# A change to a kernel

A Trainium2 kernel in raw Bass. Each change is traced through the code before it is run; then its result is given, and at the end why.

## The inputs

From the reference program:

~~~python
kernel_name = 'mk_gps_d2_gnn_r16_1be55d'
~~~

The reference program's inputs, by name, type and shape:

~~~text
x: float32 [625, 768]
src: int32 [10000]
dst: int32 [10000]
edge_type_8: int32 [10000]
L0_gnn_W1: float32 [8, 768, 768]
L0_gnn_root1: float32 [768, 768]
L0_gnn_b1: float32 [768]
L0_gnn_W2: float32 [8, 768, 768]
L0_gnn_root2: float32 [768, 768]
L0_gnn_b2: float32 [768]
L0_mix_W_qkv: float32 [768, 2304]
L0_mix_b_qkv: float32 [2304]
L0_mix_W_proj: float32 [768, 768]
L0_mix_b_proj: float32 [768]
L0_mix_random_features: float32 [256, 64]
L0_ffn_Wg: float32 [768, 8]
L0_ffn_bg: float32 [8]
L0_ffn_W1: float32 [8, 768, 192]
L0_ffn_b1: float32 [8, 192]
L0_ffn_W2: float32 [8, 192, 384]
L0_ffn_b2: float32 [8, 384]
L0_ffn_W3: float32 [8, 384, 768]
L0_ffn_b3: float32 [8, 768]
L1_gnn_W1: float32 [768, 1024]
L1_gnn_a_src1: float32 [4, 256]
L1_gnn_a_dst1: float32 [4, 256]
L1_gnn_b1: float32 [1024]
L1_gnn_g1: float32 [1024]
L1_gnn_be1: float32 [1024]
L1_gnn_Wr1: float32 [768, 1024]
L1_gnn_br1: float32 [1024]
L1_gnn_W2: float32 [1024, 768]
L1_gnn_a_src2: float32 [1, 768]
L1_gnn_a_dst2: float32 [1, 768]
L1_gnn_b2: float32 [768]
L1_gnn_g2: float32 [768]
L1_gnn_be2: float32 [768]
L1_gnn_Wr2: float32 [1024, 768]
L1_gnn_br2: float32 [768]
L1_mix_w_qkv: float32 [768, 2304]
L1_mix_w_proj: float32 [768, 768]
L1_mix_ln_in_g: float32 [768]
L1_mix_ln_in_b: float32 [768]
L1_mix_ln_out_g: float32 [768]
L1_mix_ln_out_b: float32 [768]
L1_ffn_router_w: float32 [768, 8]
L1_ffn_router_b: float32 [8]
L1_ffn_w1: float32 [8, 768, 1152]
L1_ffn_b1: float32 [8, 1152]
L1_ffn_w2: float32 [8, 1152, 768]
L1_ffn_b2: float32 [8, 768]
~~~

## The kernel

This version passes the check below. Parts that the changes do not touch are left out, as marked.

~~~python
from contextlib import ExitStack
import concourse.bass as bass
from concourse import mybir
F32 = mybir.dt.float32
F32R = mybir.dt.float32r
I32 = mybir.dt.int32
I16 = mybir.dt.int16
U16 = mybir.dt.uint16
U32 = mybir.dt.uint32
BF16 = mybir.dt.bfloat16
ALU = mybir.AluOpType
ACT = mybir.ActivationFunctionType
AX = mybir.AxisListType
ds = bass.ds
P = 128
# ... lines 16 to 21 left out
EDGES = 10000
EDGE_ROWS = 125
EDGE_COLS = EDGES // EDGE_ROWS
RELS = 8
DIM = 768
KD = DIM // P
# ... lines 28 to 33 left out
GROUPS = RELS * TILES
# ... lines 35 to 38 left out
SLOT = P
HOTS = 4
SLOTS = -(-((EDGES + GROUPS * (SLOT - 1)) // SLOT) // HOTS) * HOTS
assert HOTS % 2 == 0 and CHUNKS <= SLOTS
# ... lines 43 to 79 left out
        self.eng, self.sem, self.before, self.n = eng, sem, 0, 0
# ... lines 81 to 87 left out
        self.before, self.n = self.start + per * i, 0
    def leave(self, times):
        assert self.n == self.per, (self.n, self.per)
        self.before, self.n = self.start + self.per * times, 0
def build(nc, a, out):
    with ExitStack() as ctx:
# ... lines 94 to 97 left out
        def sem(name):
            return ctx.enter_context(nc.semaphore(name))
# ... lines 100 to 107 left out
        sorted_dram = dram("edges_sorted", (P * SLOTS, 1), I32)
        slot_rows_dram = dram("slot_rows", (XSLOTS * SLOT_ROWS, DIM), F32)
        slot_out_dram = [dram(f"slot_out{n}", (XSLOTS * SLOT_ROWS, DIM), F32) for n in range(2)]
# ... lines 111 to 113 left out
        X = keep("x_rows", [P, TILES, DIM], F32)
# ... lines 115 to 127 left out
        ident = keep("ident", [P, P], F32)
# ... lines 129 to 136 left out
        bias_rows = keep("bias_rows", [P, 2, DIM], F32)
        bias_row = [bias_rows[:, s, :] for s in range(2)]
        stage = [bias_rows[:, k // 2, k % 2 * WCOL:(k % 2 + 1) * WCOL] for k in range(STAGES)]
        ps = ctx.enter_context(nc.psum_tensor("banks", [P, 8, BANK], F32))
        graph = ExitStack()
        gr, _ = allocator(graph)
        srcl_f = gr("srcl_f", [P, SLOTS], F32)
        dst_f = gr("dst_f", [P, SLOTS], F32)
        dst_iota = gr("dst_iota", [P, COLS], I16)
        slot_group = gr("slot_group", [1, SLOTS], I32)
# ... lines 147 to 150 left out
        qk_bias = er("qk_bias", [P, 2 * KD], F32)
        sorted_sb = er("sorted_sb", [P, SLOTS], I32)
        part_i = er("part_i", [P, SLOTS], I32)
        zero_row = er("zero_row", [P, DIM], F32)
        pos_i = er("pos_i", [EDGE_ROWS, EDGE_COLS], I32)
        code_i = er("code_i", [EDGE_ROWS, EDGE_COLS], I32)
        with ExitStack() as here:
            srt, _ = allocator(here)
            XN = srt("xn_rows", [P, TILES, DIM], F32)
        with ExitStack() as here:
# ... lines 161 to 167 left out
            with ExitStack() as sorting:
                srt, _ = allocator(sorting)
                onehot_g = srt("onehot_g", [EDGE_ROWS, GROUPS, EDGE_COLS], F32)
                restart = srt("restart", [EDGE_ROWS, GROUPS, EDGE_COLS], F32)
                rank = srt("rank", [EDGE_ROWS, GROUPS, EDGE_COLS], F32)
                src_i = srt("src_i", [EDGE_ROWS, EDGE_COLS], I32)
                dst_i = srt("dst_i", [EDGE_ROWS, EDGE_COLS], I32)
                typ_i = srt("typ_i", [EDGE_ROWS, EDGE_COLS], I32)
                tile_i = srt("tile_i", [EDGE_ROWS, EDGE_COLS], I32)
                low_i = srt("low_i", [EDGE_ROWS, EDGE_COLS], I32)
                sub_i = srt("sub_i", [EDGE_ROWS, EDGE_COLS], I32)
                spot_i = srt("spot_i", [EDGE_ROWS, EDGE_COLS], I32)
                group_f = srt("group_f", [EDGE_ROWS, EDGE_COLS], F32)
                pos_f = srt("pos_f", [EDGE_ROWS, EDGE_COLS], F32)
# ... lines 182 to 194 left out
                group_of = srt("group_of", [EDGE_ROWS, 1], F32)
                fill_i = srt("fill_i", [P, SLOTS], I32)
# ... lines 197 to 210 left out
        ACC = rg("acc_rows", [P, TILES, DIM], F32)
# ... lines 212 to 225 left out
        XN1 = wide[:, :, 0:DIM]
        count = lt("count", [P, TILES, COLS], U16)
        absent = lt("absent", [P, TILES, COLS], BF16)
        with ExitStack() as here:
            ma, _ = allocator(here)
            Q, K, V = [ma(n, [P, TILES, DIM], F32) for n in ("q_rows", "k_rows", "v_rows")]
            XM = Q
            out_gain, out_shift, square = [ma(n, [P, DIM], F32) for n in ("out_gain", "out_shift", "square")]
# ... lines 234 to 256 left out
        with ExitStack() as here:
# ... lines 258 to 260 left out
            XL2 = [g22("xl2", [P, TILES, DIM])]
            a_row2 = [g2(f"a_row2_{k}", [P, DIM], F32) for k in range(2)]
            diag = [bias_row[0][:, 0:COLS], g_e[1]]
        late.close()
        with ExitStack() as here:
# ... lines 266 to 316 left out
            combT = scoresT
            gate_raw = fe("gate_raw", [P, KD, EXPERTS], F32)
            with ExitStack() as first:
                XE = allocator(first)[0]("xe_rows", [P, TILES, DIM], F32)
                out_b = allocator(first)[0]("out_b", [EXPERTS, DIM], F32)
            h_rows = fe("h_rows", [P, HID1], F32)
            slot_in = [fe(f"slot_in{s}", [P, DIM], F32) for s in range(2)]
            hT = fe2("hT", [P, HC1, P])
            y_rows = bias_row
            mixer_in = fe("mixer_in", [P, 2, DIM], F32)
            in_gain, in_shift = [mixer_in[:, k, :] for k in range(2)]
        raw_ready = sems("raw_ready", 2)
        hi_ready = sem("hi_ready")
        unit_ready = sem("unit_ready")
        unit_used = sem("unit_used")
        x_in, edges_in, rf_in = sem("x_in"), sem("edges_in"), sem("rf_in")
        bias_in = sem("bias_in")
        pad_zero, consts, masks = sem("pad_zero"), sem("consts"), sem("masks")
        vec_order = sem("vec_order")
        ln_var = sem("ln_var")
        ln_std = sem("ln_std")
        rows_ready = sem("rows_ready")
        tr_full = sem("tr_full")
        tr_hi = sem("tr_hi")
        tr_done = sem("tr_done")
        prod_full = sem("prod_full")
        prod_used = sem("prod_used")
        sort_row = sem("sort_row")
        group_ready, group_full, rf_lo = sem("group_ready"), sem("group_full"), sem("rf_lo")
        sort_sum = sem("sort_sum")
        pos_ready = sem("pos_ready")
        filled = sem("filled")
        scattered = sem("scattered")
        sorted_in = sem("sorted_in")
        rf_full, rf_hi = sem("rf_full"), sem("rf_hi")
        A_full, A_hi, A_done = sem("mixA_full"), sem("mixA_hi"), sem("mixA_done")
        B_full, B_hi, B_done = sem("mixB_full"), sem("mixB_hi"), sem("mixB_done")
        v_hi, v_lo = sem("v_hi"), sem("v_lo")
        C_full, C_hi, C_done = sem("mixC_full"), sem("mixC_hi"), sem("mixC_done")
        adj_zero = sem("adj_zero")
        dst_ready = sem("dst_ready")
        hot = sem("hot")
        apart_ready = sem("apart_ready")
        hot_b = sem("hot_b")
        slot_full = sem("slot_full")
        slot_done = sem("slot_done")
        a_ready = sem("a_ready")
        part_full, part_hi, part_lo = sem("part_full"), sem("part_hi"), sem("part_lo")
        back_hi = sem("back_hi")
        part_out = sems("part_out", STAGES)
        part_in = sems("part_in", BACKS)
        cnt_ready = sem("cnt_ready")
        agg_full, agg_used = sem("agg_full"), sem("agg_used")
        ends = {e: sem(f"{e}_end") for e in ("pe", "act", "vec")}
        gate_in = sem("gate_in")
        gate_split = sem("gate_split")
        gate_full = sem("gate_full")
        scoresT_ready = sem("scoresT_ready")
        gate_arg = sem("gate_arg")
        gate_exp = sem("gate_exp")
        comb_ready = sem("comb_ready")
        comb_full = sem("comb_full")
        combT_ready = sem("combT_ready")
# ... lines 380 to 433 left out
        U_SKIP = [U_XL[0] + GHEADS, U_XL[1] + DIM // GCOL]
        LAYERS = [[(KD, P, HID0), (HC0, HP0, HID0B), (HB0, P, DIM)], [(KD, P, HID1), (HC1, P, DIM)]]
# ... lines 436 to 474 left out
        RF_BANK, SORT_BANK, GROUP_BANK = 7, 1, 4
        assert SLOTS <= EDGE_ROWS
# ... lines 477 to 481 left out
        PR_FFN = [4 * SET, PR_SKIP[1] + DIM // GCOL * TILES]
# ... lines 483 to 489 left out
        GAT = [(GHEADS, 1, KD), (1, DIM // GCOL, GAT1 // P)]
        SKIPS = DIM // GCOL * TILES
# ... lines 492 to 502 left out
        def slots_beside(n):
            return range(n * SLOTS // CHUNKS, (n + 1) * SLOTS // CHUNKS)
# ... lines 505 to 508 left out
        def mm3(pe, dst, s, m, start, stop, after=None):
# ... lines 510 to 554 left out
        def _(sp):
            def load(u, src):
                if not (isinstance(u.n, int) and u.n < 2):
                    sp.wait_ge(unit_ready, u.n - 1)
                rows, k, n = src.shape
                dst = raw[u.slot][0:rows, 0:k * n].rearrange("p (k n) -> p k n", k=k)
                sp.dma_start(dst, src).then_inc(raw_ready[u.slot], 16)
            def store():
                for t in range(FULL):
                    sp.wait_ge(rows_done, t + 1)
                    sp.dma_start(out[t * P:(t + 1) * P, :], X[:, t, :]).then_inc(stored, 16)
                sp.wait_ge(rows_done, TILES)
                for rows in EVEN_ROWS:
                    sp.dma_start(out[FULL * P + rows.start:FULL * P + rows.stop, :], X[rows, FULL, :]).then_inc(stored, 16)
                sp.wait_ge(stored, 16 * (FULL + len(EVEN_ROWS)))
            for t, n in ((src_i, "src"), (dst_i, "dst"), (typ_i, "edge_type_8")):
                sp.dma_start(t[:, :], a[n].rearrange("(p c) -> p c", p=EDGE_ROWS)).then_inc(edges_in, 16)
            x = a["x"]
            sp.dma_start(X[:, 0:FULL, :], x[0:FULL * P, :].rearrange("(t p) d -> p t d", p=P)).then_inc(x_in, 16)
            sp.wait_ge(pad_zero, 1)
            for rows in EVEN_ROWS:
                sp.dma_start(X[rows, FULL, :], x[FULL * P + rows.start:FULL * P + rows.stop, :]).then_inc(x_in, 16)
            qkv = a["L0_mix_W_qkv"].rearrange("(k p) (s o) -> p k s o", p=P, s=3)
            for c in range(2):
                load(Unit(U_V + c), qkv[:, :, 2, wcols(c)])
# ... lines 580 to 587 stand in the diff
            def pair_load(first, name):
# ... lines 589 to 594 stand in the diff
            for h in range(2):
                relation_load(0, h)
            for h in range(HALVES):
                if h + 2 < HALVES:
                    relation_load(0, h + 2)
                if h == HALVES - 1:
                    for k in range(STAGES):
                        sp.wait_ge(part_out[k], 16 * len(range(k, TILES, STAGES)))
                    back_load(0)
                for t in range(TILES):
                    n = h * TILES + t
                    sp.wait_ge(part_hi, n + 1)
                    sp.dma_start(product_dram[h, :, t * WCOL:(t + 1) * WCOL], stage[n % STAGES]).then_inc(part_out[n % STAGES], 16)
            for k in range(STAGES):
                sp.wait_ge(part_out[k], 16 * len(range(k, BACKS * TILES, STAGES)))
            sp.wait_ge(part_full, CHUNKS)
            for h in range(1, BACKS):
                back_load(h)
            pair_load(U_ROOT2, "L0_gnn_root2")
            for k in range(STAGES):
                sp.wait_ge(part_out[k], 16 * (CHUNKS // STAGES))
            for h in range(BACKS, HALVES):
                sp.wait_ge(agg_full, TILES * (h - BACKS + 1))
                back_load(h)
            for h in range(HALVES):
                relation_load(1, h)
            sp.wait_ge(c_added, RELS - 1)
            sp.dma_start(count_dram, adj[:, 0:TILES, :].rearrange("p t c -> p (t c)")).then_inc(c_out, 16)
            def expert_loads(n, weights):
                placed_seen = False
                for u, (l, v, j) in enumerate(UNITS[n]):
                    rows, k, cols = unit_size(n, u)
                    s = u % RAWS
                    if v >= EXPERTS and not placed_seen:
                        sp.wait_ge(placed, 2 * (n + 1))
                        placed_seen = True
                    expert = v if v < EXPERTS else sp.value_load(slot_expert[0:1, v:v + 1], min_val=0, max_val=EXPERTS - 1)
                    sp.wait_ge(e_lo[n], u + 1)
                    sp.dma_start(RAW4[s][0:rows, 0:k * cols].rearrange("p (k n) -> p k n", k=k),
# ... lines 634 to 638 left out
            sp.wait_ge(e_lo[0], RAWS + SPLITS[0])
            with sp.Fori(0, 3) as i:
# ... lines 641 to 644 left out
            for layer in range(2):
                units = DIM // GCOL if layer else GHEADS
# ... lines 647 to 654 left out
        def _(pool):
# ... lines 656 to 660 left out
                hi, lo = at(W[s], slice(0, rows), slice(0, n))
                pool.tensor_tensor(hi, raw[s][0:rows, 0:n], zero_col[0:rows, :].broadcast_to([rows, n]), ALU.add).then_inc(hi_ready, 1)
                pool.wait_ge(hi_ready, u.n + 1)
                pool.tensor_tensor(lo, raw[s][0:rows, 0:n], f32(hi), ALU.subtract).then_inc(unit_ready, 1)
            def split_rest(first, times, per, n):
                with pool.Fori(0, times) as i:
                    for c in range(per):
                        split(Unit(first + c, i, per), n)
            pool.memset(X[:, FULL, :], 0.0).then_inc(pad_zero, 1)
            pool.memset(ident[:, :], 0.0).then_inc(consts, 1)
            pool.memset(eps_col[:, :], EPS).then_inc(consts, 1)
            pool.iota(iota_g[:, :], [[1, GROUPS]], base=0, channel_multiplier=0, allow_small_or_imprecise_dtypes=True).then_inc(consts, 1)
            pool.iota(iota_s[:, :], [[0, 1]], base=0, channel_multiplier=1, allow_small_or_imprecise_dtypes=True).then_inc(consts, 1)
            pool.memset(before[:, :], 0.0).then_inc(consts, 1)
            pool.memset(ones_f[:, :], 1.0).then_inc(consts, 1)
            pool.memset(f32(ones_r[:, :]), 1.0).then_inc(consts, 1)
            pool.memset(ones_g[:, :], 1.0).then_inc(consts, 1)
            pool.memset(fill_i[:, :], -1).then_inc(consts, 1)
            pool.memset(zero_col[:, :], 0.0).then_inc(consts, 1)
            pool.memset(restart[:, :, 1:EDGE_COLS], 1.0).then_inc(consts, 1)
            pool.memset(restart[:, :, 0:1], 0.0).then_inc(consts, 1)
            pool.iota(dst_iota[:, :], [[1, COLS]], base=0, channel_multiplier=0, allow_small_or_imprecise_dtypes=True).then_inc(consts, 1)
            pool.memset(zero_row[:, :], 0.0).then_inc(consts, 1)
            pool.wait_ge(consts, 14)
            pool.affine_select(out=ident[:, :], in_=ident[:, :], compare_op=ALU.not_equal, fill=1.0, base=0,
                               pattern=[[-1, P]], channel_multiplier=1).then_inc(masks, 1)
            pool.affine_select(out=before[:, :], in_=before[:, :], compare_op=ALU.is_ge, fill=1.0, base=0,
                               pattern=[[-1, P]], channel_multiplier=1).then_inc(masks, 1)
            pool.wait_ge(filled, 16)
            pool.wait_ge(pos_ready, 1)
            for c in range(EDGE_COLS):
                pool.indirect_dma_start(out=sorted_dram, out_offset=bass.IndirectOffsetOnAxis(ap=pos_i[:, c:c + 1], axis=0),
                                        in_=code_i[:, c:c + 1], in_offset=None).then_inc(scattered, 16)
            split_rest(U_ROOT1, 1, 2, UNIT)
            after_phase(pool, 1)
            pool.memset(words(adj[:, GROUPS // 2:GROUPS, :]), 0).then_inc(adj_zero, 1)
            pool.wait_ge(unit_ready, U_ROOT2)
            split_rest(U_ROOT2, 1, 2, UNIT)
            split_rest(U_REL[1], RELS, 2, UNIT)
            def expert_rows(n):
                pool.memset(in_bias_f[:, :], 0.0).then_inc(consts, 1)
                pool.iota(iota_e[:, :], [[1, EXPERTS]], base=0, channel_multiplier=0, allow_small_or_imprecise_dtypes=True).then_inc(consts, 1)
                pool.iota(iota_m[:, :], [[1, MORE]], base=0, channel_multiplier=0, allow_small_or_imprecise_dtypes=True).then_inc(consts, 1)
                pool.memset(ones_e[:, :], 1.0).then_inc(consts, 1)
                pool.memset(restart_e[:, :, 1:CHOICES], 1.0).then_inc(consts, 1)
                pool.memset(restart_e[:, :, 0:1], 0.0).then_inc(consts, 1)
                pool.memset(before_e[:, :], 0.0).then_inc(consts, 1)
                pool.iota(iota_p[:, :], [[0, 1]], base=0, channel_multiplier=1, allow_small_or_imprecise_dtypes=True).then_inc(consts, 1)
                pool.memset(is_node[:, :], 0.0).then_inc(consts, 1)
                pool.iota(pad_place[:, :], [[-1, CHOSEN]], base=PAD_FROM + CHOSEN * LAST, channel_multiplier=-CHOSEN,
                          allow_small_or_imprecise_dtypes=True).then_inc(consts, 1)
                pool.wait_ge(consts, 14 + 10 * (n + 1))
                pool.affine_select(out=is_node[:, :], in_=is_node[:, :], compare_op=ALU.is_ge, fill=1.0, base=-LAST,
                                   pattern=[[0, 1]], channel_multiplier=1).then_inc(masks, 1)
                pool.affine_select(out=pad_place[:, :], in_=pad_place[:, :], compare_op=ALU.is_ge, fill=0.0, base=-LAST,
                                   pattern=[[0, CHOSEN]], channel_multiplier=1).then_inc(masks, 1)
                pool.affine_select(out=before_e[:, :], in_=before_e[:, :], compare_op=ALU.is_ge, fill=1.0, base=0,
# ... lines 718 to 749 left out
        def _(act):
            def std_of(n):
                act.activation(warm[:, n:n + 1], eps_col[:, :], ACT.Sqrt)
                act.wait_ge(ln_var, TILES * (n + 1))
                act.activation(std[:, :], mv[:, :, 1], ACT.Sqrt, bias=eps_col[:, :]).then_inc(ln_std, 1)
            def transposes_hi(start, kd=KD):
                for t in range(TILES):
                    tile_hi(start, t, kd)
            def tile_hi(start, t, kd=KD):
                for i, ks in enumerate(groups_of(kd)):
                    g = start + t * len(groups_of(kd)) + i
                    (into, k), n = chunk_of(ks[0]), len(ks)
                    act.wait_ge(tr_full, g + 1)
                    act.activation(into[0][:, k:k + n, t * P:(t + 1) * P], ps[:, tr_bank(g), 0:n * P].rearrange("p (k n) -> p k n", k=n),
                                   ACT.Copy).then_inc(tr_hi, 1)
            def unit_hi(n):
                u = Unit(n)
                act.wait_ge(raw_ready[u.slot], u.loads)
                if n >= 2:
                    act.wait_ge(unit_used, n - 1)
                act.activation(W[u.slot][0][:, 0:unit_cols(n)], raw[u.slot][:, 0:unit_cols(n)], ACT.Copy).then_inc(hi_ready, 1)
            def value_hi(j):
                col, t = j // TILES, j % TILES
                act.wait_ge(prod_used, PR_V0 + j + 1)
                act.activation(value_cols(col, t, 0), by_head(v_f[j % 2]), ACT.Copy).then_inc(v_hi, 1)
            for h in range(2):
# ... lines 776 to 782 stand in the diff
            act.activation(rfT[0][:, :], ps[:, RF_BANK, 0:FEATS], ACT.Copy).then_inc(rf_hi, 1)
            std_of(0)
            unit_hi(U_V)
            transposes_hi(TR_0)
            unit_hi(U_V + 1)
            act.wait_ge(consts, 14)
            act.dma_start(slot_rows_dram.rearrange("(s p) d -> p s d", p=P), zero_row[:, :].unsqueeze(1).broadcast_to([P, XSLOTS, DIM])).then_inc(cleared, 16)
            for j in range(SET):
                value_hi(j)
                if j == TILES + 1:
                    unit_hi(U_MIX)
            def projection(n, j):
                act.wait_ge(A_full, 4 * j + 2 * n + 2)
                act.activation(halves((kT, qT)[n][0][:, :]), ps[:, (K_BANKS, Q_BANKS)[n], 0:HALF], ACT.Identity,
                               bias=qk_bias[:, (1 - n) * KD + j:(1 - n) * KD + j + 1]).then_inc(A_hi, 1)
            def key_features(j, n):
                t = KEY_TILES[n]
                act.wait_ge(B_full, 5 * j + n + 1)
                act.activation(phi_k[0][:, :, t, :].rearrange("p s t m -> p s (t m)"), ps[:, KEY_BANKS[n], 0:(t.stop - t.start) * FEATS],
                               ACT.Relu).then_inc(B_hi, 1)
            def query_features(j, g):
                half, m = g // 2, g % 2
# ... lines 805 to 810 stand in the diff
                    key_features(j, n)
                unit_hi(U_MIX + 2 * j + 2)
                projection(1, j)
                act.wait_ge(B_full, 5 * j + 4)
                act.activation(kvT_f, ps[:, O_BANKS.start, 0:2 * FEATS], ACT.Copy).then_inc(B_hi, 1)
                for g in range(2):
                    query_features(j, g)
                unit_hi(U_MIX + 2 * j + 3)
                query_features(j, 2)
                if j + 1 < PAIRS:
                    projection(0, j + 1)
                query_features(j, 3)
                act.wait_ge(C_full, 5 * j + 5)
                act.activation(halves(attnT[0][:, j, :]), ps[:, O_BANKS, 0:HALF], ACT.Copy, scale=MIX0_SCALE).then_inc(C_hi, 1)
            act.wait_ge(cleared, 16)
            end_phase(act, "act", 1)
            act.dma_start(bias_row[0][:, :], a["L0_gnn_b1"].partition_broadcast(P)).then_inc(bias_in, 16)
            act.dma_start(bias_row[1][:, :], a["L0_gnn_b2"].partition_broadcast(P)).then_inc(bias_in, 16)
            act.wait_ge(dst_ready, 1)
            def one_hot(s):
                k, i = s % HOTS, s // 2
                if i >= 2:
                    act.wait_ge(hot_b, i - 1)
                if s >= HOTS:
                    act.wait_ge(slot_full, s - HOTS + 1)
# ... lines 836 to 867 left out
            for n in range(CHUNKS):
                part_rows_hi(0, n)
                for s in slots_beside(n):
                    if s % 2 == 1 and s + HOTS < SLOTS:
# ... lines 872 to 876 left out
            act.wait_ge(slot_done, SLOTS)
# ... lines 878 to 1098 left out
        def _(vec):
            order = Order(vec, vec_order)
            def row_stats(src, t, width=DIM):
# ... lines 1102 to 1105 left out
            def normalise(n, src, dst, ready=True, width=DIM, gain=None, shift=None, counted=False):
# ... lines 1107 to 1163 left out
            every = [EDGE_ROWS, GROUPS, EDGE_COLS]
            vec.wait_ge(edges_in, 48)
# ... lines 1166 to 1179 left out
            vec.wait_ge(rf_hi, 1)
            vec.tensor_tensor(rfT[1][:, :], ps[:, RF_BANK, 0:FEATS], f32(rfT[0][:, :]), ALU.subtract).then_inc(rf_lo, 1)
# ... lines 1182 to 1191 left out
            vec.tensor_copy(in_row[:, :], rank[:, :, EDGE_COLS - 1]).then_inc(sort_row, 1)
# ... lines 1193 to 1206 left out
                        value_lo(j - 1)
                value_lo(last - 1)
            vec.wait_ge(bias_in, 32)
            values(0, 3)
            vec.wait_ge(sort_sum, 2)
            order.step(vec.tensor_scalar(need_i[:, :], ps[0:EDGE_ROWS, SORT_BANK, GROUPS:2 * GROUPS], float(SLOT - 1), None, ALU.add))
            order.wait()
            order.step(vec.tensor_scalar(need_s[:, :], need_i[:, :], SLOT.bit_length() - 1, None, ALU.arith_shift_right))
            order.wait()
            order.step(vec.tensor_copy(need_f[:, :], need_s[:, :]))
            order.wait()
            order.step(vec.tensor_tensor_scan(slot_end[:, :], ones_g[:, :], need_f[:, :], 0.0, ALU.mult, ALU.add))
            order.wait()
            order.step(vec.tensor_tensor(slot_base[:, :], slot_end[:, :], need_f[:, :], ALU.subtract))
            order.step(vec.tensor_scalar(past[:, :], slot_end[:, :], iota_s[:, :], None, ALU.is_le))
            order.wait()
            order.step(vec.scalar_tensor_tensor(offset_g[:, :], slot_base[:, :], float(SLOT), ps[0:EDGE_ROWS, SORT_BANK, 0:GROUPS], ALU.mult, ALU.add))
            vec.tensor_reduce(group_of[:, :], past[:, :], AX.X, ALU.add).then_inc(group_ready, 1)
            order.wait()
            order.step(vec.scalar_tensor_tensor(rank[:, :, :], rank[:, :, :], -1.0, offset_g[:, :].unsqueeze(2).broadcast_to(every), ALU.add, ALU.add))
            values(3, 6)
            order.wait()
            order.step(vec.tensor_tensor(rank[:, :, :], rank[:, :, :], onehot_g[:, :, :], ALU.mult))
            values(6, 8)
            unit_lo(U_MIX)
            values(8, SET)
            order.wait()
            vec.wait_ge(group_full, 1)
            order.step(vec.tensor_scalar(slot_group[:, :], ps[0:1, GROUP_BANK, 0:SLOTS], float(GROUPS - 1), None, ALU.min))
            order.step(vec.tensor_reduce(pos_f[:, :], rank[:, :, :].rearrange("p g c -> p c g"), AX.X, ALU.add))
            def projection(n, j):
                t = (kT, qT)[n]
                vec.wait_ge(A_hi, 2 * j + n + 1)
                vec.scalar_tensor_tensor(halves(t[1][:, :]), ps[:, (K_BANKS, Q_BANKS)[n], 0:HALF], qk_bias[:, (1 - n) * KD + j:(1 - n) * KD + j + 1],
                                         halves(f32(t[0][:, :])), ALU.add, ALU.subtract).then_inc(A_done, 1)
            def key_features(j, n):
                t = KEY_TILES[n]
                hi, lo = [part[:, :, t, :].rearrange("p s t m -> p s (t m)") for part in phi_k]
                vec.wait_ge(B_hi, 4 * j + n + 1)
                vec.scalar_tensor_tensor(lo, ps[:, KEY_BANKS[n], 0:(t.stop - t.start) * FEATS], 0.0, f32(hi), ALU.max, ALU.subtract).then_inc(B_done, 1)
            def query_features(j, g):
                half, m = g // 2, g % 2
                hi, lo = at(phi_qT, slice(None), m, slice(None), cols_half(half))
                vec.wait_ge(C_hi, 5 * j + g + 1)
                vec.scalar_tensor_tensor(lo, ps[:, QUERY_BANKS[m], 0:HALF], 0.0, f32(hi), ALU.max, ALU.subtract).then_inc(C_done, 1)
            def keys_values(j):
                of_hi, of_lo = kv_parts(O_BANKS.start + 1)
                part = kv_part.rearrange("p (s m d) -> p s m d", s=2, m=2)
                vec.wait_ge(B_full, 5 * j + 5)
                order.step(vec.tensor_copy(part, of_lo))
                order.wait()
                order.step(vec.tensor_tensor(part, of_hi, part, ALU.add))
                order.wait()
# ... lines 1260 to 1265 stand in the diff
            order.wait()
            order.step(vec.tensor_scalar(low_i[:, :], spot_i[:, :], P - 1, None, ALU.bitwise_and))
            order.step(vec.tensor_scalar(sub_i[:, :], spot_i[:, :], 7, None, ALU.arith_shift_right))
# ... lines 1269 to 1275 stand in the diff
                for n in range(3):
                    key_features(j, n)
                unit_lo(U_MIX + 2 * j + 2)
                projection(1, j)
                for g in range(2):
                    query_features(j, g)
                keys_values(j)
                unit_lo(U_MIX + 2 * j + 3)
                query_features(j, 2)
                if j + 1 < PAIRS:
                    projection(0, j + 1)
                query_features(j, 3)
                hi, lo = [halves(t[:, j, :]) for t in attnT]
                vec.wait_ge(C_hi, 5 * j + 5)
                vec.scalar_tensor_tensor(lo, ps[:, O_BANKS, 0:HALF], MIX0_SCALE, f32(hi), ALU.mult, ALU.subtract).then_inc(C_done, 1)
            add_bias(X, bias_row[1])
            vec.wait_ge(sorted_in, 16)
            order.step(vec.tensor_scalar(part_i[:, :], sorted_sb[:, :], 10, None, ALU.arith_shift_right))
            order.wait()
            order.step(vec.tensor_copy(srcl_f[:, :], part_i[:, :]))
            order.step(vec.tensor_scalar(sorted_sb[:, :], sorted_sb[:, :], 1023, None, ALU.bitwise_and))
            order.wait()
            vec.tensor_copy(dst_f[:, :], sorted_sb[:, :]).then_inc(dst_ready, 1)
            order.wait()
            vec.wait_ge(dst_ready, 1)
            add_products(PR_PROJ, X)
            end_phase(vec, "vec", 1)
            def one_hot(s):
                k = s % HOTS
                ins = vec.tensor_scalar(src_hot[k][:, :], dst_iota[:, 0:P], srcl_f[:, s:s + 1], None, ALU.is_equal)
                if s % 2 == 0:
                    ins = vec.tensor_scalar(dst_hot[k][:, :], dst_iota[:, :], dst_f[:, s:s + 1], None, ALU.is_equal)
                ins.then_inc(hot, 1)
            def add_slot(s):
                g = vec.value_load(slot_group[0:1, s:s + 1], min_val=0, max_val=GROUPS - 1)
                if s > 0:
                    vec.wait_ge(slot_done, s)
                block_of = adj[:, ds(g, 1), :].rearrange("p g (h c) -> p (g h) c", h=2)
                vec.wait_ge(slot_full, s + 1)
                vec.tensor_tensor(block_of, block_of, ps[:, 2 * (s % 2):2 * (s % 2) + 2, 0:HALF], ALU.add).then_inc(slot_done, 1)
            def split_lo(u):
                vec.wait_ge(hi_ready, u.n + 1)
                vec.tensor_tensor(W[u.slot][1][:, :], raw[u.slot][:, :], f32(W[u.slot][0][:, :]), ALU.subtract).then_inc(unit_ready, 1)
            def part_rows_lo(n):
                h, t = n // TILES, n % TILES
# ... lines 1321 to 1363 left out
            for n in range(CHUNKS):
                for s in slots_beside(n):
                    add_slot(s)
                    if s + HOTS < SLOTS:
# ... lines 1368 to 1615 left out
            for t in range(TILES):
                own = csum[:, t, t * P:(t + 1) * P]
                vec.tensor_tensor(own, own, ident[:, :], ALU.add).then_inc(c_ready, 1)
# ... lines 1619 to 1656 left out
            def gat(layer):
# ... lines 1658 to 1679 left out
                def diagonal(h):
# ... lines 1681 to 1690 left out
                    for t in range(TILES):
                        vec.tensor_scalar(diag[layer][:, t * P:(t + 1) * P], ident[:, :], alpha[0][h % 2][:, t:t + 1], None, ALU.mult).then_inc(diag_ready, 1)
# ... lines 1693 to 1732 left out
                def output_row(t):
                    row = wide[:, t, 0:DIM].rearrange("p (c n) -> p c n", c=2)
# ... lines 1735 to 1738 left out
                def norm_row(t):
                    vec.wait_ge(o_used, seen + t + 1)
                    row_stats(wide, t, DIM)
# ... lines 1742 to 1745 left out
                    order.step(vec.scalar_tensor_tensor(wide[:, t, 0:DIM], wide[:, t, 0:DIM], mv[:, t, 0:1], bias_row[1][:, :], ALU.subtract, ALU.mult))
                def add_row(t):
# ... lines 1748 to 1751 left out
                    order.step(vec.scalar_tensor_tensor(X[:, t, :], wide[:, t, 0:DIM], rstd[:, t:t + 1], X[:, t, :], ALU.mult, ALU.add))
# ... lines 1753 to 1841 left out
        def _(pe):
            def transposes(start, src, ready=None, kd=KD):
                g = start
                for t in range(TILES):
                    if ready is not None:
                        pe.wait_ge(rows_ready, ready + t + 1)
                    for ks in groups_of(kd):
                        if g >= 8:
                            pe.wait_ge(tr_done, g - 7)
                        for k in ks:
                            ins = pe.transpose(ps[:, g % 8, (k - ks[0]) * P:(k - ks[0] + 1) * P], src[:, t, k * P:(k + 1) * P], ident[:, :])
                        ins.then_inc(tr_full, 1)
                        g += 1
                return g
            def products(start, first, act_of, kd=KD, units=2, cols=WCOL):
                g = start
                for c in range(units):
                    pe.wait_ge(unit_ready, first + c + 1)
                    w = unit_view((first + c) % 2, kd, cols)
                    for t in range(TILES):
                        if g >= 8:
                            pe.wait_ge(prod_used, g - 7)
                        for k in range(kd):
                            act_t, m = act_of(k)
                            ins = mm3(pe, ps[:, g % 8, 0:cols], at(act_t, slice(None), m, slice(t * P, (t + 1) * P)), at(w, slice(None), k),
                                      k == 0, k == kd - 1, unit_used if c > 0 and t == 0 and k == 0 else None)
                        ins.then_inc(prod_full, 1)
                        g += 1
                used()
# ... lines 1871 to 1877 stand in the diff
            pe.wait_ge(rf_lo, 1)
            transposes(TR_0, XN, ROWS_0)
            def values(tiles, c):
                pe.wait_ge(unit_ready, U_V + c + 1)
                w = unit_view((U_V + c) % 2, KD, WCOL)
                for t in tiles:
                    j = c * TILES + t
                    pe.wait_ge(tr_done, TR_0 + max(2 * (t + 1), v_bank(j) + 1 + (8 if v_bank(j) < 2 else 0)))
                    if j >= 8:
                        pe.wait_ge(prod_used, PR_V0 + j - 7)
                    for k in range(KD):
                        act_t, m = chunk_of(k)
                        ins = mm3(pe, ps[:, v_bank(j), 0:WCOL], at(act_t, slice(None), m, slice(t * P, (t + 1) * P)), at(w, slice(None), k), k == 0, k == KD - 1)
                    ins.then_inc(prod_full, 1)
            values(range(EARLY), 0)
            pe.wait_ge(sort_row, 1)
            pe.wait_ge(consts, 12)
            pe.wait_ge(tr_done, TR_0 + SET)
            pe.matmul(ps[0:EDGE_ROWS, SORT_BANK, 0:GROUPS], before[0:EDGE_ROWS, 0:EDGE_ROWS], in_row[:, :], start=True, stop=True).then_inc(sort_sum, 1)
            pe.matmul(ps[0:EDGE_ROWS, SORT_BANK, GROUPS:2 * GROUPS], ones_f[0:EDGE_ROWS, 0:EDGE_ROWS], in_row[:, :], start=True, stop=True).then_inc(sort_sum, 1)
            values(range(EARLY, TILES), 0)
            used()
            values(range(2), 1)
            pe.wait_ge(group_ready, 1)
            values(range(2, TILES), 1)
            used()
            def projection(n, j, half):
# ... lines 1905 to 1918 left out
                return ins
            def key_features(j, n, unit_done=False):
                tiles = KEY_TILES[n]
                for t in range(tiles.start, tiles.stop):
                    i = t - tiles.start
                    ins = heads3(KEY_BANKS[n], slice(i * FEATS, (i + 1) * FEATS), at(kT, slice(None), slice(t * P, (t + 1) * P)), rfT,
                                 unit_done and i == 0)
                ins.then_inc(B_full, 1)
            def query_features(j, g, unit_done=False):
                half, m = g // 2, g % 2
                heads3(QUERY_BANKS[m], slice(0, HALF), at(rfT, slice(None), slice(m * P, (m + 1) * P)), at(qT, slice(None), cols_half(half)),
                       unit_done).then_inc(C_full, 1)
            def keys_values(j):
                for s in range(2):
                    for t in range(TILES):
                        rows_of = slice(0, LAST if t == FULL else P)
                        for h in range(2):
                            ins = pe.matmul(ps[:, O_BANKS.start, s * FEATS:(s + 1) * FEATS], attnT[s][rows_of, j, t * P:(t + 1) * P],
                                            phi_k[h][rows_of, s, t, :], start=(t == 0 and h == 0), stop=(t == FULL and h == 1))
                            if s == 0 and t == 0 and h == 0:
                                ins.then_inc(unit_used, 1)
                ins.then_inc(B_full, 1)
            def attention(j, half):
                for s in range(2):
                    for m in range(2):
                        ins = mm3(pe, ps[:, O_BANKS.start + half, 0:HALF], at(kv, slice(None), kv_block(s, m)),
                                  at(phi_qT, slice(None), m, s, cols_half(half)), s == 0 and m == 0, s == 1 and m == 1)
                return ins
            pe.transpose(ps[0:1, GROUP_BANK, 0:SLOTS], group_of[0:SLOTS, :], ident[0:SLOTS, 0:SLOTS]).then_inc(group_full, 1)
            pe.wait_ge(prod_used, PR_V0 + 8)
            for half in range(2):
                projection(0, 0, half)
            for j in range(PAIRS):
                pe.wait_ge(A_done, 2 * j + 1)
                if j > 0:
                    pe.wait_ge(C_done, 5 * (j - 1) + 3)
                key_features(j, 0, j == 0)
                key_features(j, 1)
                if j > 0:
                    pe.wait_ge(C_done, 5 * (j - 1) + 4)
                else:
                    pe.wait_ge(prod_used, PR_V0 + SET)
                projection(1, j, 0)
                pe.wait_ge(B_done, 4 * j + 1)
                key_features(j, 2)
                projection(1, j, 1)
                if j == 0:
                    pe.wait_ge(v_lo, SET)
                else:
                    pe.wait_ge(C_done, 5 * j)
                pe.wait_ge(B_done, 4 * j + 3)
                keys_values(j)
                pe.wait_ge(A_done, 2 * j + 2)
                query_features(j, 0)
                query_features(j, 1)
                pe.wait_ge(B_hi, 4 * j + 4)
                for g in range(4):
                    ins = pe.transpose(ps[:, O_BANKS.start + 1, g * P:(g + 1) * P], kvT_f[:, g * P:(g + 1) * P], ident[:, :])
# ... lines 1977 to 2045 left out
            pe.wait_ge(slot_done, SLOTS)
# ... lines 2047 to 2058 left out
            def experts(n):
# ... lines 2060 to 2067 left out
                for t in range(TILES):
                    ins = pe.transpose(ps[:, 2, t * EXPERTS:(t + 1) * EXPERTS], scoresT[:, t * P:(t + 1) * P], ident[0:EXPERTS, 0:EXPERTS])
# ... lines 2070 to 2080 left out
                for t in range(TILES):
                    ins = pe.transpose(ps[0:EXPERTS, 5 + t // 4, (t % 4) * P:(t % 4 + 1) * P], comb[:, t, :], ident[:, :])
# ... lines 2083 to 2092 left out
                group_of, full_of, bank_until = {}, {}, {}
# ... lines 2094 to 2098 left out
                def transposes_of(l, v):
# ... lines 2100 to 2105 left out
                    for bank, ks in zip(T_BANKS[n][l], t_chunks(n, l)):
                        if bank in bank_until:
                            pe.wait_ge(t_lo[n], bank_until[bank])
                        for i, k in enumerate(ks):
                            src = slot_in[v % 2][:, k * rows:(k + 1) * rows] if l == 0 else h_rows[:, h_cols(n, l - 1, slice(k * rows, (k + 1) * rows))]
                            ins = pe.transpose(ps[0:rows, bank, i * P:(i + 1) * P], src, ident[:, :])
# ... lines 2112 to 2116 left out
                    group_of[l, v] = groups
                def layer(l, v):
# ... lines 2119 to 2129 left out
                    for j in range(parts(n, l)):
# ... lines 2131 to 2133 left out
                        if j == 0:
                            pe.wait_ge(t_lo[n], group_of[l, v])
# ... lines 2136 to 2168 left out
            def rows_products(tr, src, ready, start, first):
                def transposes_of(t):
                    pe.wait_ge(rows_ready, ready + t + 1)
                    for i, ks in enumerate(groups_of(KD)):
# ... lines 2173 to 2176 left out
                        for k in ks:
                            ins = pe.transpose(ps[:, tr_bank(g), (k - ks[0]) * P:(k - ks[0] + 1) * P], src[:, t, k * P:(k + 1) * P], ident[:, :])
# ... lines 2179 to 2202 left out
            for d in range(TILES):
                if d >= 2:
                    pe.wait_ge(c_done, d - 1)
                for t in range(TILES):
                    ins = pe.transpose(ps[:, 4 + 2 * (d % 2) + t // FULL, (t % FULL) * P:(t % FULL + 1) * P], csum[:, t, d * P:(d + 1) * P], ident[:, :])
# ... lines 2208 to 2219 left out
            def gat(layer):
# ... lines 2221 to 2246 left out
                def weights_t(g):
# ... lines 2248 to 2250 left out
                    for t in range(TILES):
                        ins = pe.transpose(ps[:, 4 + t // FULL, (t % FULL) * P:(t % FULL + 1) * P], g_p[g % 2][:, t * P:(t + 1) * P], ident[:, :])
# ... lines 2253 to 2321 left out
_INPUTS = ['x', 'src', 'dst', 'edge_type_8', 'L0_gnn_W1', 'L0_gnn_root1', 'L0_gnn_b1', 'L0_gnn_W2', 'L0_gnn_root2', 'L0_gnn_b2',
           'L0_mix_W_qkv', 'L0_mix_b_qkv', 'L0_mix_W_proj', 'L0_mix_b_proj', 'L0_mix_random_features',
# ... lines 2324 to 2328 left out
def kernel(**inputs):
# ... lines 2330 to 2337 left out
    result = nc.dram_tensor("rows_out", (NODES, DIM), F32, kind="ExternalOutput").ap()
# ... lines 2339 to 2341 left out
~~~

## The check

Each version is built for the chip and then run in the instruction-level simulator with its race detector on. The run must end, and the outputs must be finite and agree with the reference within bounds. A version can fail by a data race, a semaphore race, a deadlock, NaN or inf, wrong values, a read of memory that it has not written, or a refusal by the build. The simulator fills memory that was never written with NaN and refuses most reads of bytes that still belong to an earlier tile.

## Change 1, to the kernel above

~~~diff
--- before.py
+++ after.py
@@ -580,8 +580,6 @@
             for j in range(PAIRS):
                 for c in range(2):
                     load(Unit(U_MIX + 2 * j + c), qkv[:, :, 1 - c, j * P:(j + 1) * P])
-            sp.wait_ge(scattered, 16 * EDGE_COLS)
-            sp.dma_start(sorted_sb[:, :], sorted_dram.rearrange("(p c) o -> p (c o)", p=P)).then_inc(sorted_in, 16)
             def relation_load(layer, h):
                 w = a[("L0_gnn_W1", "L0_gnn_W2")[layer]].rearrange("r (k p) o -> r p k o", p=P)
                 load(Unit(U_REL[layer] + h), w[h // 2, :, :, wcols(h % 2)])
@@ -589,6 +587,8 @@
                 for c in range(2):
                     load(Unit(first + c), chunks(a[name])[:, :, wcols(c)])
             pair_load(U_PROJ, "L0_mix_W_proj")
+            sp.wait_ge(scattered, 16 * EDGE_COLS)
+            sp.dma_start(sorted_sb[:, :], sorted_dram.rearrange("(p c) o -> p (c o)", p=P)).then_inc(sorted_in, 16)
             pair_load(U_ROOT1, "L0_gnn_root1")
             def back_load(h):
                 sp.dma_start(back_rows[h % BACKS][:, :, :].rearrange("p t n -> p (t n)"), product_dram[h]).then_inc(part_in[h % BACKS], 16)
@@ -776,7 +776,7 @@
                 act.dma_start(rf2[:, :, h * HEAD0:(h + 1) * HEAD0], a["L0_mix_random_features"].rearrange("(c p) d -> p c d", p=P)).then_inc(rf_in, 16)
             act.dma_start(bias_row[0][:, :], a["L0_mix_b_qkv"][2 * DIM:3 * DIM].partition_broadcast(P)).then_inc(bias_in, 16)
             act.dma_start(bias_row[1][:, :], a["L0_mix_b_proj"].partition_broadcast(P)).then_inc(bias_in, 16)
-            act.dma_start(qk_bias[:, :], a["L0_mix_b_qkv"][0:2 * DIM].rearrange("(j p) -> p j", p=P), allow_slow_non_contiguous=True).then_inc(rf_in, 16)
+            act.dma_start(qk_bias[:, :], a["L0_mix_b_qkv"][0:2 * DIM].rearrange("(j p) -> p j", p=P), allow_slow_non_contiguous=True).then_inc(filled, 16)
             act.wait_ge(consts, 9)
             act.dma_start(sorted_dram.rearrange("(p c) o -> p (c o)", p=P), fill_i[:, :]).then_inc(filled, 16)
             act.wait_ge(rf_full, 1)
@@ -805,6 +805,7 @@
                 act.wait_ge(C_full, 5 * j + g + 1)
                 act.activation(phi_qT[0][:, m, :, cols_half(half)], ps[:, QUERY_BANKS[m], 0:HALF], ACT.Relu).then_inc(C_hi, 1)
             unit_hi(U_MIX + 1)
+            act.wait_ge(filled, 32)
             projection(0, 0)
             for j in range(PAIRS):
                 for n in range(3):
@@ -1260,6 +1261,7 @@
                 order.step(vec.tensor_copy(kv_own(kv[0]), part))
                 order.wait()
                 vec.tensor_tensor(kv_own(kv[1]), part, kv_own(f32(kv[0][:, :])), ALU.subtract).then_inc(B_done, 1)
+            vec.wait_ge(filled, 32)
             projection(0, 0)
             order.wait()
             order.step(vec.tensor_copy(spot_i[:, :], pos_f[:, :]))
@@ -1269,7 +1271,6 @@
             order.wait()
             vec.scalar_tensor_tensor(pos_i[:, :], low_i[:, :], float(SLOTS), sub_i[:, :], ALU.mult, ALU.add).then_inc(pos_ready, 1)
             unit_lo(U_MIX + 1)
-            vec.wait_ge(filled, 16)
             for part in kv:
                 order.step(vec.memset(f32(part[:, :]), 0.0))
             for j in range(PAIRS):
@@ -1871,7 +1872,7 @@
             def used(n=1):
                 pe.drain().then_inc(unit_used, n)
             pe.wait_ge(masks, 2)
-            pe.wait_ge(rf_in, 48)
+            pe.wait_ge(rf_in, 32)
             for c in range(2):
                 ins = pe.transpose(ps[:, RF_BANK, c * P:(c + 1) * P], rf2[:, c, :], ident[:, :])
             ins.then_inc(rf_full, 1)
~~~

### Trace

1. Hunks, in order.
 - SP: the `scattered` wait and the `sorted_sb` load (`sorted_in`) move from before to after `pair_load(U_PROJ, ...)`.
 - ACT: the `qk_bias` load increments `filled` instead of `rf_in`.
 - ACT: `act.wait_ge(filled, 32)` is added before `projection(0, 0)`.
 - VectorE: `vec.wait_ge(filled, 32)` is added before `projection(0, 0)`.
 - VectorE: `vec.wait_ge(filled, 16)` before the `kv` memsets is removed.
 - PE: the `rf_in` wait drops from 48 to 32.

2. SP move. Can the later sorted load close a cycle? `load` waits `unit_ready >= u.n - 1`. Units U_PROJ and U_PROJ+1 need U_PROJ-1 and U_PROJ. In the last pair, j = PAIRS-1, VectorE runs `unit_lo(U_MIX + 2 * j + 2)` and `unit_lo(U_MIX + 2 * j + 3)`. With 2*PAIRS mix units these are U_PROJ and U_PROJ+1. VectorE waits for `sorted_in` only after that loop and `add_bias`. The two loads therefore do not need `sorted_in`, and no cycle closes.

3. Does the moved load still read complete data? SP waits `scattered >= 16 * EDGE_COLS`, which is 16*80 = 1280. The Pool loop issues 80 scatters of 16 each, so 1280 is the full total. `vec.wait_ge(sorted_in, 16)` still precedes the first read of `sorted_sb`. ROOT1 is loaded after it, and Pool splits ROOT1 after its scatters. This closes.

4. `rf_in`. The `rf2` loads for h = 0 and 1 give 32, and `qk_bias` gave the third 16. PE transposes only `rf2`, so 32 is the total and covers both halves. No printed wait still asks for 48.

5. Readers of `qk_bias`. The ACT and VectorE `projection` functions read it as bias. `filled` now gets 16 from `qk_bias` and 16 from the fill of `sorted_dram`. Its total is 32, so each engine's wait for 32 covers both DMAs. Later projections follow on the same engines.

6. Can `filled` reach 32? The fill is issued after `consts >= 9`. Counting Pool's list: ident 1, eps 2, iota_g 3, iota_s 4, before 5, ones_f 6, ones_r 7, ones_g 8, fill_i 9. Nothing before that needs `filled`. ACT issues both DMAs before its own wait, so there is no hang.

7. The removed VectorE wait. It ordered the fill's read of `fill_i` before the `kv` memsets, whatever the unseen layout. The new wait for 32 stands earlier on the same queue and covers the complete fill, so this closes.

8. The remaining reader of `filled` is Pool: `pool.wait_ge(filled, 16)`, then `pool.wait_ge(pos_ready, 1)`, then the scatters. Before the change only the fill incremented `filled`, so 16 meant that the fill had landed. Now `qk_bias` alone can supply 16. ACT issues it before `act.wait_ge(consts, 9)`, and the fill after. Both can also be in flight together and supply a mixture, for example 9 from one and 7 from the other. The Trainium skill's DMA page warns that two in-flight DMAs sharing a semaphore let a wait pass before the intended one has landed, and that one issuing engine gives no completion order.

9. Does that race reach `sorted_dram`? Pool also needs `pos_ready`, whose producer is the VectorE `scalar_tensor_tensor(pos_i...)`. That instruction stands behind `vec.wait_ge(filled, 32)` on the same strict FIFO queue. A scatter therefore follows the fill's completion through VectorE. The DRAM writes are ordered and the values would be right, so neither a data race nor wrong values follows.

10. Does the `pos_ready` chain also make the wait for 16 sound? It stands after that wait. At `pool.wait_ge(filled, 16)` nothing orders Pool behind either DMA, and ACT has no wait on `qk_bias` between issuing the two. Two unordered increment sources can meet one threshold that is below their total of 32. The printed waits `edges_in` 48, `bias_in` 32, `scattered` 1280 and `rf_in` 32 on shared DMA semaphores each ask for the full sum issued so far. This one asks for a partial sum, which is the semaphore race that the check names.

11. Weighing. Loads, deadlock order, `kv` reuse and both projections close. The fault is Pool's unchanged threshold of 16 on a semaphore that now has two independent DMA producers. The ambiguity is present on every schedule, while the data stay protected by `pos_ready`. The remaining doubt is whether the detector reports an ambiguous wait whose data are ordered by another route. The forecast is a semaphore race on `filled`.

Verdict before the run: it fails with a semaphore race (chance of passing: 27 in 100).

### Result

The version failed with a semaphore race.

~~~text
SemaphoreRace: Pool (I-1897) waits for semaphore $127 filled >= 16, which can be met by Activation (I-2431) (incremented it to 16) and also by Activation (I-2433) (incremented it to 32): on hardware the wait may pass after either.
~~~

## Trying a fix

Steps 8 and 10 found this fault. Activation's I-2431, the `qk_bias` load, and I-2433, the `sorted_dram` fill, both raise `filled`; Pool's I-1897 is the unchanged `pool.wait_ge(filled, 16)`. A repair must make Pool ask for the full 32.

~~~diff
--- before.py
+++ after.py
@@ -687,5 +687,5 @@
             pool.affine_select(out=before[:, :], in_=before[:, :], compare_op=ALU.is_ge, fill=1.0, base=0,
                                pattern=[[-1, P]], channel_multiplier=1).then_inc(masks, 1)
-            pool.wait_ge(filled, 16)
+            pool.wait_ge(filled, 32)
             pool.wait_ge(pos_ready, 1)
             for c in range(EDGE_COLS):
~~~

With 32, Pool's wait counts both DMAs that raise `filled`, so no partial sum can meet it. Activation issues both after at most `consts >= 9`, which Pool has supplied before this wait, so no cycle forms. VectorE and Activation already ask for 32. The remaining risk is a second fault hidden by the first, in the moved `sorted_sb` load or in a left-out wait on `rf_in` or `filled`; the trace makes that unlikely. Chance of passing: 91 in 100.

The patched version passed the check.

The patched version passed, so the threshold of 16 was the only fault that stopped the check; it was not run on a chip. The patch cures the ambiguous wait, and every hunk of the change stays. It gives up no overlap for the scatters, since `pos_ready` already held them behind the same 32. That no left-out line waits on `filled` or `rf_in` at an old count was a guess, which the pass supports. No hunk was tested alone. Asking for 32 is not the only possible repair, as the text before the run has it: putting the `qk_bias` load back on `rf_in`, with the waits on `rf_in` and `filled` as they were before the change, would leave 16 as the full count of the fill (not run with the moved `sorted_sb` load).

## Why change 1 failed

The message reports a wait that either of two increments can meet. An increment that a wait does not count is safe if it is ordered after the wait, or after the increments that the wait counts. Here neither holds: Activation issues the two DMAs with no wait on the first between them, and nothing orders either after Pool's wait. Before the change `filled` had the fill of `sorted_dram` as its single printed increment, so 16 was the whole total.

On a chip the early wait should do no harm (not run): `pos_ready` still holds the scatters behind the completed fill, and Pool never reads `qk_bias`. By the code, only the checker objects.

The trace in hindsight. The forecast was right. Steps 8 and 10 decided it. Recounted: `fill_i` is the ninth `consts` increment, the scatters give 16 * 80 = 1280, and `rf2` alone gives 32. Step 9's route through `pos_ready` holds in the printed lines, and the result settles step 11's doubt: the checker reports the ambiguous wait although another route orders the data. Step 2 rested on U_PROJ being U_MIX + 2 * PAIRS, whose definition is left out, so the printed lines do not confirm it; the patched version keeps the moved `sorted_sb` load and its run ended, so no deadlock follows from the move.

To carry over. When a DMA's increment is moved onto another semaphore, recheck every wait on that semaphore, on all engines: a threshold that was the full total may now be met by the wrong DMA. Where the increments that the threshold leaves out can meet it in place of those it counts, and are ordered neither after the wait nor after those it counts, the checker rejects it even if a later wait orders the data.
